# A change to a kernel

A Trainium2 kernel in Tile for eight cores. Each change is traced through the code before it is run; then its result is given, and at the end why.

## The inputs

From the reference program:

~~~python
kernel_name = 'mk_sandwich_d1_jaxref_r4_9d0476'
~~~

The reference program's inputs, by name, type and shape, before any split over the cores:

~~~text
L0_attn_x: bfloat16 [4, 1024, 256]
L0_attn_W_dq: bfloat16 [64, 256]
L0_attn_W_uq: bfloat16 [256, 64]
L0_attn_W_dkv: bfloat16 [64, 256]
L0_attn_W_uk: bfloat16 [256, 64]
L0_attn_W_uv: bfloat16 [256, 64]
L0_attn_W_o: bfloat16 [256, 256]
L0_ffn_Wg: bfloat16 [256, 8]
L0_ffn_gamma: bfloat16 [8, 256]
L0_ffn_beta: bfloat16 [8, 256]
L0_ffn_W1: bfloat16 [8, 256, 1024]
L0_ffn_b1: bfloat16 [8, 1024]
L0_ffn_W2: bfloat16 [8, 1024, 256]
L0_ffn_b2: bfloat16 [8, 256]
~~~

## The kernel

This version passes the check below.

~~~python
import itertools
import numpy as np
import ml_dtypes
import concourse.bass as bass
from concourse import mybir
F32 = mybir.dt.float32
BF16 = mybir.dt.bfloat16
F16 = mybir.dt.float16
ALU = mybir.AluOpType
ACTF = mybir.ActivationFunctionType
AX = mybir.AxisListType
def input_shard_spec():
    return {"L0_attn_x": (("core_a", "core_b"), None, None)}
def kernel(tc, ins, outs):
    nc = tc.nc
    out = outs[0]
    x = ins["L0_attn_x"]
    NE, D, FF = 8, 256, 1024
    C = 112
    p_idx = np.arange(128)
    blk_np = np.repeat((p_idx[:, None] // 16 == np.arange(8)[None, :])[:, :, None], 128, axis=2)
    blk_np = blk_np.reshape(128, 1024).astype(np.float16)
    dm = np.zeros((2, 128, 64), np.float32)
    for hh in range(2):
        dm[hh] = np.where(p_idx[:, None] <= 2 * np.arange(64)[None, :] + hh, 0.0, -60000.0)
    dm_np = dm.astype(np.float16)
    tri_np = (p_idx[:, None] < p_idx[None, :]).astype(np.float32)
    pack_np = np.concatenate(
        [tri_np, np.ones((128, 128)), np.tile(np.arange(1, C + 1)[None, :], (128, 1))],
        axis=1,
    ).astype(ml_dtypes.bfloat16)
    dmq_np = np.zeros((2, 128, 1792), np.float32)
    for hh in range(2):
        dmq_np[hh] = np.where(np.arange(1792)[None, :] - 768 <= 2 * p_idx[:, None] + hh, 0.0, -1e30)
    dmq_d = nc.inline_tensor(dmq_np.astype(ml_dtypes.bfloat16), name="c_dmq")
    pack_d = nc.inline_tensor(pack_np, name="c_pack")
    blk_d = nc.inline_tensor(blk_np, name="c_blk")
    dm_d = nc.inline_tensor(dm_np, name="c_dm")
    half = nc.sync.partition_id() % 2
    half_pe = nc.tensor.partition_id() % 2
    with tc.block(schedule_with_timeline_sim=True):
        with (
            tc.sbuf_pool(name="const", bufs=1) as cp,
            tc.sbuf_pool(name="work", bufs=2) as wp,
            tc.sbuf_pool(name="prob", bufs=4) as pp,
            tc.psum_pool(name="ps_s", bufs=2) as ps_s,
            tc.psum_pool(name="ps_o", bufs=1) as ps_o,
            tc.psum_pool(name="ps_m", bufs=1) as ps_m,
            tc.psum_pool(name="ps_f", bufs=2) as ps_f,
        ):
            x_sb = cp.tile([128, 8, 256], BF16, name="x_sb")
            x_own = cp.tile([128, 4, 256], BF16, name="x_own")
            xv = x[0].rearrange("(t p) c -> p t c", p=128)
            nc.sync.dma_start(out=x_sb[:, 0:2, :], in_=xv[:, 0:2, :])
            wdq = cp.tile([64, 256], BF16, name="wdq")
            wdkv = cp.tile([64, 256], BF16, name="wdkv")
            wuq = cp.tile([128, 2, 64], BF16, name="wuq")
            wuk = cp.tile([128, 2, 64], BF16, name="wuk")
            wuv = cp.tile([128, 2, 64], BF16, name="wuv")
            wo = cp.tile([128, 2, 256], BF16, name="wo")
            ident_t = cp.tile([128, 128], BF16, name="ident")
            ident = ident_t[:]
            pack = cp.tile([128, 256 + C], BF16, name="pack")
            tri = pack[:, 0:128]
            ones = pack[:, 128:256]
            iota1 = pack[:, 256 : 256 + C]
            blk = cp.tile([128, 8, 128], F16, name="blk")
            dmask = cp.tile([128, 64], F16, name="dmask")
            xo = x[0].rearrange("(j p h) c -> h p j c", p=128, h=2)
            nc.sync.dma_start(out=wdkv[:], in_=ins["L0_attn_W_dkv"][:])
            nc.sync.dma_start(out=wdq[:], in_=ins["L0_attn_W_dq"][:])
            nc.sync.dma_start(out=wuq[:], in_=ins["L0_attn_W_uq"][:].rearrange("(a p) l -> p a l", p=128))
            nc.sync.dma_start(out=wuk[:], in_=ins["L0_attn_W_uk"][:].rearrange("(a p) l -> p a l", p=128))
            nc.sync.dma_start(out=blk[:], in_=blk_d[:].rearrange("p (i q) -> p i q", i=8))
            nc.sync.dma_start(out=x_sb[:, 2:4, :], in_=xv[:, 2:4, :])
            nc.sync.dma_start(out=dmask[:], in_=dm_d[bass.ds(half, 1), :, :].squeeze(0))
            nc.sync.dma_start(out=wuv[:], in_=ins["L0_attn_W_uv"][:].rearrange("(a p) l -> p a l", p=128))
            nc.sync.dma_start(out=wo[:], in_=ins["L0_attn_W_o"][:].rearrange("(a p) l -> p a l", p=128))
            nhalf = cp.tile([128, 8], F32, name="nhalf")
            nc.gpsimd.memset(nhalf[:], -0.5)
            warm = cp.tile([128, 1], F32, name="warm")
            nc.scalar.activation(warm[:], nhalf[:, 0:1], ACTF.Exp)
            dcol = cp.tile([128, 128], F32, name="dcol")
            nc.gpsimd.iota(
                dcol[:], pattern=[[1, 128]], base=0, channel_multiplier=-1, allow_small_or_imprecise_dtypes=True
            )
            nc.vector.tensor_scalar(ident, dcol[:], 0.0, None, ALU.is_equal)
            wg = cp.tile([128, 2, 8], BF16, name="wg")
            nc.sync.dma_start(out=wg[:], in_=ins["L0_ffn_Wg"][:].rearrange("(a p) e -> p a e", p=128))
            vecs = cp.tile([128, 128], BF16, name="vecs")
            nc.gpsimd.memset(vecs[:], 0.0)
            nc.sync.dma_start(out=vecs[0:16, :], in_=ins["L0_ffn_gamma"][:].rearrange("e (a p) -> (e a) p", p=128))
            nc.sync.dma_start(out=vecs[16:32, :], in_=ins["L0_ffn_beta"][:].rearrange("e (a p) -> (e a) p", p=128))
            nc.sync.dma_start(out=vecs[32:96, :], in_=ins["L0_ffn_b1"][:].rearrange("e (a p) -> (e a) p", p=128))
            nc.sync.dma_start(out=vecs[96:112, :], in_=ins["L0_ffn_b2"][:].rearrange("e (a p) -> (e a) p", p=128))
            nc.sync.dma_start(out=x_sb[:, 4:8, :], in_=xv[:, 4:8, :])
            nc.sync.dma_start(out=x_own[:], in_=xo[bass.ds(half, 1), :, :, :].squeeze(0))
            nc.sync.dma_start(out=pack[:], in_=pack_d[:])
            w1 = cp.tile([128, NE, 2, FF], BF16, name="w1")
            w2 = cp.tile([128, NE, 8, D], BF16, name="w2")
            for e in range(NE):
                nc.sync.dma_start(out=w1[:, e], in_=ins["L0_ffn_W1"][e].rearrange("(a p) f -> p a f", p=128))
                nc.sync.dma_start(out=w2[:, e], in_=ins["L0_ffn_W2"][e].rearrange("(a p) d -> p a d", p=128))
            ident16 = cp.tile([128, 128], F16, name="ident16")
            nc.vector.tensor_scalar(ident16[:], dcol[:], 0.0, None, ALU.is_equal)
            v_aug = cp.tile([128, 8, 16, 17], BF16, name="v_aug")
            nc.gpsimd.memset(v_aug[:, :, :, 16:17], 1.0)
            def rpow(dst, src, eps):
                n = src.shape[-1]
                t = wp.tile([128, 8], F32, name="rp_t")
                nc.vector.tensor_scalar(t[:, 0:n], src, eps, None, ALU.add)
                nc.gpsimd.tensor_tensor(dst, t[:, 0:n], nhalf[:, 0:n], ALU.pow)
            with tc.high_priority(offset=-3000):
                wz = cp.tile([128, 128], BF16, name="wz")
                nc.vector.memset(wz[:], 0.0)
                wu = ps_o.tile([128, 128], F32, name="o")
                for _ in range(100):
                    nc.tensor.matmul(wu[:], lhsT=wz[:], rhs=wz[:], start=True, stop=True)
            wT = cp.tile([128, 2, 128], BF16, name="wT")
            pw = ps_f.tile([128, 2, 128], BF16, tag="f")
            for a in range(2):
                nc.tensor.transpose(pw[:, a, 0:64], wdq[:, a * 128 : (a + 1) * 128], ident[0:64, 0:64])
                nc.tensor.transpose(pw[:, a, 64:128], wdkv[:, a * 128 : (a + 1) * 128], ident[0:64, 0:64])
            nc.scalar.copy(wT[:], pw[:])
            wuqT = cp.tile([64, 2, 128], BF16, name="wuqT")
            pu = ps_f.tile([64, 2, 128], BF16, tag="f")
            for a in range(2):
                nc.tensor.transpose(pu[:, a, :], wuq[:, a, :], ident)
            nc.scalar.copy(wuqT[:], pu[:])
            z16 = cp.tile([64, 64], F16, name="z16")
            pz = ps_m.tile([64, 64], F32, tag="m")
            for a in range(2):
                nc.tensor.matmul(pz[:], lhsT=wuq[:, a, :], rhs=wuk[:, a, :], start=(a == 0), stop=(a == 1))
            nc.scalar.copy(z16[:], pz[:])
            mk = cp.tile([64, 256], F16, name="mk")
            pm = ps_f.tile([64, 256], F32, tag="f")
            nc.tensor.matmul(pm[:], lhsT=z16[:], rhs=wdq[:], start=True, stop=True)
            nc.scalar.copy(mk[:], pm[:])
            woT = cp.tile([128, 2, 256], BF16, name="woT")
            veff = cp.tile([64, 256], F16, name="veff")
            def prep_veff():
                pwo = ps_f.tile([128, 2, 256], BF16, tag="f")
                for a in range(2):
                    for b in range(2):
                        nc.tensor.transpose(pwo[:, a, b * 128 : (b + 1) * 128], wo[:, b, a * 128 : (a + 1) * 128], ident)
                nc.scalar.copy(woT[:], pwo[:])
                pv = ps_m.tile([64, 256], F32, tag="m")
                for a in range(2):
                    nc.tensor.matmul(pv[:], lhsT=wuv[:, a, :], rhs=woT[:, a, :], start=(a == 0), stop=(a == 1))
                nc.scalar.copy(veff[:], pv[:])
            vecT = cp.tile([128, 112], F32, name="vecT")
            b1T = cp.tile([128, 64], BF16, name="b1T")
            gbT = cp.tile([128, 2, 2, 8], F32, name="gbT")
            nb1 = cp.tile([128, 64], F32, name="nb1")
            def prep_vecs():
                pvt = ps_f.tile([128, 128], BF16, tag="f")
                nc.tensor.transpose(pvt[:], vecs[:], ident)
                nc.vector.tensor_copy(vecT[:], pvt[:, 0:112])
                nc.vector.tensor_copy(b1T[:], pvt[:, 32:96])
                nc.gpsimd.tensor_copy(gbT[:], vecT[:, 0:32].rearrange("p (n e a) -> p n a e", n=2, a=2))
                nc.gpsimd.tensor_scalar(nb1[:], vecT[:, 32:96], -1.0, 0.0, ALU.mult, ALU.add)
            kT = cp.tile([128, 2, 1024], F16, name="kT")
            qm_all = cp.tile([128, 4, 2, 8, 128], F16, name="qm_all")
            def prep(j):
                on_act = nc.scalar.copy
                on_dve = nc.vector.tensor_copy
                early = on_act if j < 2 else on_dve
                h = wp.tile([128, 2, 256], F16, name="h")
                mv = wp.tile([128, 2, 2], F32, name="mv")
                rs = wp.tile([128, 2], F32, name="rs")
                for u in range(2):
                    st = wp.tile([128, 6], F32, name="st")
                    nc.vector.bn_stats(out=st[:], in_=x_sb[:, 2 * j + u, :])
                    nc.vector.bn_aggr(out=mv[:, u, :], in_=st[:])
                rpow(rs[:], mv[:, :, 1], 1e-5)
                if j == 0:
                    for u in range(2):
                        nc.vector.tensor_scalar(
                            h[:, u, :], x_sb[:, 2 * j + u, :], mv[:, u, 0:1], rs[:, u : u + 1], ALU.subtract, ALU.mult
                        )
                else:
                    nmr = wp.tile([128, 2], F32, name="nmr")
                    nc.vector.scalar_tensor_tensor(nmr[:], mv[:, :, 0], -1.0, rs[:], ALU.mult, ALU.mult)
                    for u in range(2):
                        nc.gpsimd.tensor_scalar(
                            h[:, u, :], x_sb[:, 2 * j + u, :], rs[:, u : u + 1], nmr[:, u : u + 1], ALU.mult, ALU.add
                        )
                ph = ps_f.tile([128, 2, 256], F16, tag="f")
                for u in range(2):
                    for a in range(2):
                        nc.tensor.transpose(
                            ph[:, a, u * 128 : (u + 1) * 128], h[:, u, a * 128 : (a + 1) * 128], ident16[:]
                        )
                hT = wp.tile([128, 2, 256], F16, name="hT")
                if j < 2:
                    on_dve(hT[:, 0], ph[:, 0])
                    on_act(hT[:, 1], ph[:, 1])
                else:
                    on_dve(hT[:], ph[:])
                pc = ps_f.tile([64, 256], F32, tag="f")
                for a in range(2):
                    nc.tensor.matmul(pc[:], lhsT=wT[:, a, 64:128], rhs=hT[:, a, :], start=(a == 0), stop=(a == 1))
                pa = ps_m.tile([64, 128], F32, tag="m")
                for a in range(2):
                    own = hT[:, a, :].rearrange("p (q h) -> p q h", h=2)[:, :, bass.ds(half_pe, 1)]
                    nc.tensor.matmul(
                        pa[:], lhsT=wT[:, a, 0:64], rhs=own.rearrange("p q h -> p (q h)"), start=(a == 0), stop=(a == 1)
                    )
                ca = wp.tile([64, 256], F16, name="ca")
                on_dve(ca[:], pc[:])
                aq = wp.tile([64, 128], F16, name="aq")
                early(aq[:], pa[:])
                pq = ps_f.tile([128, 2, 128], F32, tag="f")
                for g in range(2):
                    nc.tensor.matmul(pq[:, g, :], lhsT=wuqT[:, g, :], rhs=aq[:], start=True, stop=True)
                pk = ps_f.tile([128, 2, 256], F32, tag="f")
                for g in range(2):
                    nc.tensor.matmul(pk[:, g, :], lhsT=mk[:, g * 128 : (g + 1) * 128], rhs=ca[:], start=True, stop=True)
                qT = wp.tile([128, 2, 128], F16, name="qT")
                for g in range(2):
                    on_dve(qT[:, g], pq[:, g])
                early(kT[:, 0, j * 256 : (j + 1) * 256], pk[:, 0, :])
                qm = qm_all[:, j]
                for g in range(2):
                    eng = nc.gpsimd if (j > 1 or (j == 1 and g == 1)) else nc.vector
                    eng.tensor_tensor(
                        qm[:, g], qT[:, g, :].unsqueeze(1).to_broadcast([128, 8, 128]), blk[:], ALU.mult
                    )
                    if g == 0:
                        early(kT[:, 1, j * 256 : (j + 1) * 256], pk[:, 1, :])
                if j == 0:
                    prep_veff()
                pvv = ps_m.tile([128, 2, 256], F32, tag="m")
                for u in range(2):
                    nc.tensor.matmul(pvv[:, u, :], lhsT=ca[:, u * 128 : (u + 1) * 128], rhs=veff[:], start=True, stop=True)
                on_act(v_aug[:, 2 * j : 2 * j + 2, :, 0:16], pvv[:].rearrange("p u (h d) -> p u h d", d=16))
            pend = [cp.tile([128, 16, 128], BF16, name=f"pend{i}") for i in range(2)]
            def attention(j, hook=None):
                qm = qm_all[:, j]
                o = ps_o.tile([128, 16, 17], F32, name="o")
                first = [True]
                chunks = [(kb, g) for kb in range(2 * j + 1) for g in range(2)] + [(2 * j + 1, None)]
                def scores(kb, g):
                    s = ps_s.tile([128, 2, 512], F32, name="s")
                    end = g is None
                    masked = kb >= 2 * j
                    for n in range(2):
                        gg = n if end else g
                        rhs = qm[:, gg, :, 64:128] if end else qm[:, gg, 4 * n : 4 * n + 4, :]
                        nc.tensor.matmul(
                            s[:, n, :],
                            lhsT=kT[:, gg, kb * 128 : (kb + 1) * 128],
                            rhs=rhs,
                            start=True,
                            stop=not masked,
                        )
                        if masked:
                            nh = 8 if end else 4
                            dst = s[:, n, :].rearrange("p (i q) -> p i q", i=nh)[:, :, 0:64]
                            nc.tensor.matmul(
                                dst,
                                lhsT=ident16[:],
                                rhs=dmask[:].unsqueeze(1).to_broadcast([128, nh, 64]),
                                start=False,
                                stop=True,
                            )
                    if not end:
                        p = pp.tile([128, 8, 128], BF16, name="p")
                        nc.scalar.activation(
                            p[:], s[:].rearrange("p a (i q) -> p (a i) q", q=128), ACTF.Exp, scale=0.25
                        )
                    else:
                        p = pend[j % 2]
                        nc.scalar.activation(
                            p[:, :, 64:128], s[:].rearrange("p a (i q) -> p (a i) q", q=64), ACTF.Exp, scale=0.25
                        )
                    return p
                def pvmm(kb, g, p, last):
                    heads = range(16) if g is None else range(8 * g, 8 * g + 8)
                    for n, hd in enumerate(heads):
                        nc.tensor.matmul(
                            o[:, hd, :],
                            lhsT=p[:, n, :],
                            rhs=v_aug[:, kb, hd, :],
                            start=first[0],
                            stop=last,
                            skip_group_check=True,
                        )
                        first[0] = False
                prev = None
                for c in chunks:
                    with tc.high_priority():
                        p = scores(*c)
                    if prev is not None:
                        pvmm(*prev, False)
                    if hook is not None:
                        hook()
                    prev = (*c, p)
                pvmm(*prev, True)
                return o
            x1 = cp.tile([128, 4, 256], F32, name="x1")
            xf = cp.tile([128, 4, 256], F32, name="xf")
            xh = cp.tile([128, 4, 256], F16, name="xh")
            cw16 = cp.tile([128, 4, 8], F16, name="cw16")
            mask = cp.tile([128, 4, 8], BF16, name="mask")
            oh = cp.tile([128, 4, NE, C], BF16, name="oh")
            iota8 = cp.tile([128, 8], F32, name="iota8")
            nc.gpsimd.iota(iota8[:], pattern=[[1, 8]], base=0, channel_multiplier=0, allow_small_or_imprecise_dtypes=True)
            rl_all = cp.tile([128, 4, 16], F32, name="rl_all")
            pos_all = cp.tile([128, 4, 8], BF16, name="pos_all")
            ehalf = cp.tile([128, 3], F32, name="ehalf")
            nc.gpsimd.memset(ehalf[:, 0:2], -0.5)
            nc.gpsimd.memset(ehalf[:, 2:3], 0.5)
            etile = cp.tile([128, 1], F32, name="etile")
            nc.gpsimd.memset(etile[:], float(np.e))
            def at(t, j):
                return t[:, j] if isinstance(j, int) else t[:, bass.ds(j, 1)].squeeze(1)
            def post(j, o, fb=None):
                x1j, xoj = at(x1, j), at(x_own, j)
                if fb is None:
                    rl, xfj, xhj, cwj = rl_all[:, j, :], xf[:, j, :], xh[:, j, :], cw16[:, j, :]
                else:
                    rl, xfj, xhj, cwj = fb
                nc.vector.reciprocal(rl, o[:, :, 16])
                y = wp.tile([128, 16, 16], F32, name="y")
                nc.vector.tensor_tensor(y[:], o[:, :, 0:16], rl.unsqueeze(2).to_broadcast([128, 16, 16]), ALU.mult)
                yf = y[:].rearrange("p h d -> p (h d)")
                st = wp.tile([128, 6], F32, name="st2")
                mv = wp.tile([128, 2], F32, name="mv2")
                rs = wp.tile([128, 1], F32, name="rs2")
                nc.vector.bn_stats(out=st[:], in_=yf)
                nc.vector.bn_aggr(out=mv[:], in_=st[:])
                rpow(rs[:], mv[:, 1:2], 1e-5)
                nc.vector.scalar_tensor_tensor(x1j, yf, rs[:, 0:1], xoj, ALU.mult, ALU.add)
                nsh = wp.tile([128, 1], F32, name="nsh")
                nc.vector.scalar_tensor_tensor(nsh[:], mv[:, 0:1], -1.0, rs[:], ALU.mult, ALU.mult)
                st1 = wp.tile([128, 6], F32, name="st3")
                mv1 = wp.tile([128, 2], F32, name="mv3")
                nc.vector.bn_stats(out=st1[:], in_=x1j)
                nc.vector.bn_aggr(out=mv1[:], in_=st1[:])
                vv = wp.tile([128, 3], F32, name="vv")
                pw3 = wp.tile([128, 3], F32, name="pw3")
                nc.vector.tensor_scalar(
                    vv[:, 1:3], mv1[:, 1:2].to_broadcast([128, 2]), 1.0 + 1e-6, 1e-11, ALU.mult, ALU.add
                )
                nc.vector.tensor_scalar(vv[:, 0:1], mv1[:, 1:2], 1e-5, None, ALU.add)
                nc.gpsimd.tensor_tensor(pw3[:], vv[:], ehalf[:], ALU.pow)
                r1 = pw3[:, 0:1]
                nc.vector.tensor_scalar(xhj, x1j, mv1[:, 0:1], pw3[:, 1:2], ALU.subtract, ALU.mult)
                rinv = wp.tile([128, 1], F32, name="rinv")
                nc.vector.tensor_tensor(rinv[:], r1, pw3[:, 2:3], ALU.mult)
                nmr = wp.tile([128, 1], F32, name="nmr1")
                nc.vector.scalar_tensor_tensor(nmr[:], mv1[:, 0:1], -1.0, r1, ALU.mult, ALU.mult)
                nc.gpsimd.tensor_scalar(xfj, x1j, r1, nmr[:, 0:1], ALU.mult, ALU.add)
                nc.gpsimd.tensor_scalar(x1j, x1j, 1.0, nsh[:, 0:1], ALU.mult, ALU.add)
                px = ps_m.tile([128, 2, 128], F16, tag="m")
                for a in range(2):
                    nc.tensor.transpose(px[:, a, :], xhj[:, a * 128 : (a + 1) * 128], ident16[:])
                xhT = wp.tile([128, 2, 128], F16, name="xhT")
                nc.vector.tensor_copy(xhT[:], px[:])
                pg = ps_m.tile([128, 8], F32, tag="m")
                for a in range(2):
                    nc.tensor.matmul(pg[:], lhsT=xhT[:, a, :], rhs=wg[:, a, :], start=(a == 0), stop=(a == 1))
                top = wp.tile([128, 8], F32, name="top")
                nc.vector.max(out=top[:], in_=pg[:])
                ix = wp.tile([128, 8], mybir.dt.uint32, name="ix")
                nc.vector.max_index(out=ix[:], in_max=top[:], in_values=pg[:])
                ixf = wp.tile([128, 2], F32, name="ixf")
                nc.vector.tensor_copy(ixf[:], ix[:, 0:2])
                m1 = wp.tile([128, 8], F32, name="m1")
                nc.vector.tensor_scalar(m1[:], iota8[:], ixf[:, 0:1], None, ALU.is_equal)
                if fb is None:
                    msk = mask[:, j, :]
                else:
                    msk_t = wp.tile([128, 8], BF16, name="msk_fb")
                    msk = msk_t[:]
                nc.vector.scalar_tensor_tensor(msk, iota8[:], ixf[:, 1:2], m1[:], ALU.is_equal, ALU.add)
                def weights():
                    dlt = wp.tile([128, 1], F32, name="dlt")
                    nc.vector.tensor_scalar(dlt[:], top[:, 1:2], top[:, 0:1], rinv[:, 0:1], ALU.subtract, ALU.mult)
                    ex = wp.tile([128, 1], F32, name="ex")
                    nc.gpsimd.tensor_tensor(ex[:], etile[:], dlt[:], ALU.pow)
                    wts = wp.tile([128, 2], F32, name="wts")
                    nc.vector.tensor_scalar(wts[:, 1:2], ex[:], 1.0, None, ALU.add)
                    nc.vector.reciprocal(wts[:, 0:1], wts[:, 1:2])
                    nc.vector.tensor_tensor(wts[:, 1:2], ex[:], wts[:, 0:1], ALU.mult)
                    m2 = wp.tile([128, 8], F32, name="m2")
                    nc.vector.tensor_scalar(m2[:], iota8[:], ixf[:, 1:2], wts[:, 1:2], ALU.is_equal, ALU.mult)
                    nc.vector.scalar_tensor_tensor(cwj, m1[:], wts[:, 0:1], m2[:], ALU.mult, ALU.add)
                if fb is not None:
                    weights()
                    return
                pr = ps_m.tile([128, 8], F32, tag="m")
                nc.tensor.matmul(pr[:], lhsT=tri, rhs=mask[:, j, :], start=True, stop=(j % 2 == 0))
                if j % 2 == 1:
                    nc.tensor.matmul(pr[:], lhsT=ones, rhs=mask[:, j - 1, :], start=False, stop=True)
                pos = pos_all[:, j, :]
                nc.vector.scalar_tensor_tensor(pos, pr[:], 1.0, mask[:, j, :], ALU.add, ALU.mult)
                for n in range(2):
                    nc.vector.tensor_tensor(
                        oh[:, j, 4 * n : 4 * n + 4],
                        iota1.unsqueeze(1).to_broadcast([128, 4, C]),
                        pos[:, 4 * n : 4 * n + 4].unsqueeze(2).to_broadcast([128, 4, C]),
                        ALU.is_equal,
                    )
                weights()
            b2p = cp.tile([8, 256], F16, name="b2p")
            def prep_b2():
                pb = ps_f.tile([128, 2, 8], F32, tag="f")
                for e in range(NE):
                    for a in range(2):
                        for f in range(8):
                            nc.tensor.matmul(
                                pb[:, a, e : e + 1],
                                lhsT=w2[:, e, f, a * 128 : (a + 1) * 128],
                                rhs=b1T[:, 8 * e + f : 8 * e + f + 1],
                                start=(f == 0),
                                stop=(f == 7),
                            )
                    yield
                bt = wp.tile([128, 2, 8], F16, name="bt")
                nc.vector.tensor_tensor(bt[:], pb[:], vecT[:, 96:112].rearrange("p (e a) -> p a e", a=2), ALU.add)
                pbt = ps_f.tile([8, 256], F16, tag="f")
                for a in range(2):
                    nc.tensor.transpose(pbt[:, a * 128 : (a + 1) * 128], bt[:, a, :], ident16[:])
                nc.vector.tensor_copy(b2p[:], pbt[:])
                yield
            acc = cp.tile([128, 4, 256], F32, name="acc")
            outb = cp.tile([128, 4, 256], BF16, name="outb")
            def ffn(j0, late):
                tiles = (j0, j0 + 1)
                def evac_copy(dst, src):
                    if late:
                        nc.scalar.copy(dst, src)
                    else:
                        nc.vector.tensor_copy(dst, src)
                xn = wp.tile([128, 2, NE, C], BF16, name="xn", bufs=1)
                if late:
                    xn_late[0] = xn
                for hf in range(2):
                    for a in range(2):
                        px = ps_f.tile([128, 4, C], F32, tag="f")
                        for n, j in enumerate(tiles):
                            nc.tensor.matmul(
                                px[:],
                                lhsT=xh[:, j, a * 128 : (a + 1) * 128],
                                rhs=oh[:, j, 4 * hf : 4 * hf + 4, :],
                                start=(n == 0),
                                stop=(n == 1),
                            )
                        if late and hf == 1:
                            for i in range(4):
                                e = 4 * hf + i
                                ga = vecT[:, 2 * e + a : 2 * e + a + 1]
                                be = vecT[:, 16 + 2 * e + a : 17 + 2 * e + a]
                                nc.scalar.activation(xn[:, a, e, :], px[:, i, :], ACTF.Identity, bias=be, scale=ga)
                        else:
                            gb = [
                                gbT[:, n, a, 4 * hf : 4 * hf + 4].unsqueeze(2).to_broadcast([128, 4, C])
                                for n in range(2)
                            ]
                            xg = wp.tile([128, 4, C], F32, name="xg")
                            nc.vector.tensor_tensor(xg[:], px[:], gb[0], ALU.mult)
                            nc.gpsimd.tensor_tensor(xn[:, a, 4 * hf : 4 * hf + 4, :], xg[:], gb[1], ALU.add)
                        yield
                oht = wp.tile([128, 2, NE, 128], BF16, name="oht", bufs=1)
                cwT = wp.tile([8, 2, 128], F16, name="cwT")
                pws = ps_f.tile([128, 8], F32, tag="f")
                for e in range(NE):
                    for n, j in enumerate(tiles):
                        nc.tensor.matmul(
                            pws[0:C, e : e + 1], lhsT=oh[:, j, e, :], rhs=cw16[:, j, e : e + 1], start=(n == 0), stop=(n == 1)
                        )
                wsl = wp.tile([128, 8], F32, name="wsl")
                nc.vector.tensor_copy(wsl[0:C, :], pws[0:C, :])
                for n, j in enumerate(tiles):
                    pt = ps_f.tile([128, NE, 128], BF16, tag="f")
                    for e in range(NE):
                        nc.tensor.transpose(pt[0:C, e, :], oh[:, j, e, :], ident)
                    evac_copy(oht[0:C, n], pt[0:C])
                    pct = ps_f.tile([8, 128], F16, tag="f")
                    nc.tensor.transpose(pct[:], cw16[:, j, :], ident16[:])
                    evac_copy(cwT[:, n, :], pct[:])
                    yield
                eo = wp.tile([128, NE, 256], BF16, name="eo", bufs=1)
                def mm1(e):
                    hT = wp.tile([128, 8, C], BF16, name="hT_ffn", bufs=3)
                    if late or e > 0:
                        pl = ps_s.tile([128, 2, 512], F32, name="s")
                        halves = [pl[:, hf, 0 : 4 * C].rearrange("p (f c) -> p f c", c=C) for hf in range(2)]
                    else:
                        halves = [None, None]
                    for hf in range(2):
                        ph = halves[hf]
                        if ph is None:
                            pht = ps_f.tile([128, 4, C], F32, tag="f")
                            ph = pht[:]
                        for i in range(4):
                            f = 4 * hf + i
                            for a in range(2):
                                nc.tensor.matmul(
                                    ph[:, i, :],
                                    lhsT=w1[:, e, a, f * 128 : (f + 1) * 128],
                                    rhs=xn[:, a, e, :],
                                    start=(a == 0),
                                    stop=(a == 1),
                                )
                        nc.vector.tensor_tensor(
                            hT[:, 4 * hf : 4 * hf + 4, :],
                            ph,
                            nb1[:, 8 * e + 4 * hf : 8 * e + 4 * hf + 4].unsqueeze(2).to_broadcast([128, 4, C]),
                            ALU.max,
                        )
                    return hT
                def mm2(e, hT):
                    po = ps_f.tile([128, 256], F32, tag="f")
                    for f in range(8):
                        nc.tensor.matmul(
                            po[0:C, :], lhsT=hT[:, f, :], rhs=w2[:, e, f, :], start=(f == 0), stop=(f == 7)
                        )
                    nc.scalar.activation(eo[0:C, e, :], po[0:C, :], ACTF.Copy, scale=wsl[0:C, e : e + 1])
                hT = mm1(0)
                for e in range(NE):
                    nxt = mm1(e + 1) if e + 1 < NE else None
                    yield
                    mm2(e, hT)
                    hT = nxt
                    yield
                for n, j in enumerate(tiles):
                    py = ps_f.tile([128, 256], F32, tag="f")
                    nc.tensor.matmul(py[:], lhsT=cwT[:, n, :], rhs=b2p[:], start=True, stop=False)
                    for e in range(NE):
                        nc.tensor.matmul(
                            py[:], lhsT=oht[0:C, n, e, :], rhs=eo[0:C, e, :], start=False, stop=(e == NE - 1)
                        )
                    nc.vector.tensor_tensor(acc[:, j, :], py[:], xf[:, j, :], ALU.add)
                    yield
            LO, HI = 2.0**-100, 2.0**110
            flag = cp.tile([128, 1], mybir.dt.int32, name="flag")
            xn_late = [None]
            def guard():
                ok = wp.tile([128, 96], BF16, name="ok", bufs=1)
                t = wp.tile([128, 64], F32, name="ok_t", bufs=1)
                rl = rl_all[:].rearrange("p j h -> p (j h)")
                nc.vector.tensor_scalar(t[:], rl, 1.0 / HI, None, ALU.is_ge)
                nc.vector.scalar_tensor_tensor(ok[:, 0:64], rl, 1.0 / LO, t[:], ALU.is_le, ALU.mult)
                nc.vector.tensor_scalar(
                    ok[:, 64:96], pos_all[:].rearrange("p j e -> p (j e)"), float(C), None, ALU.is_le
                )
                red = wp.tile([128, 1], BF16, name="ok_red", bufs=1)
                nc.vector.tensor_reduce(red[:], ok[:], AX.X, ALU.min)
                pf = ps_m.tile([128, 1], F32, tag="m")
                nc.tensor.matmul(pf[:], lhsT=ones, rhs=red[:], start=True, stop=True)
                nc.vector.tensor_scalar(flag[:], pf[:], 127.5, None, ALU.is_lt)
                return nc.values_load(flag[0:1, 0:1], min_val=0, max_val=1)
            def fallback():
                dmq = oh[:, 0:2].rearrange("p j e c -> p (j e c)")
                nc.sync.dma_start(out=dmq, in_=dmq_d[bass.ds(half, 1), :, :].squeeze(0))
                sm = x_sb[:].rearrange("p t c -> p (t c)").bitcast(F32)
                p = blk[:].rearrange("p i q -> p (i q)").bitcast(BF16)
                hTf = pend[0][:].rearrange("p (f b) c -> p f (b c)", b=2)[:, :, 0:128]
                qf = qm_all[:].rearrange("p j g i q -> p (j g i) q")
                oS = wp.tile([128, 16, 17], F32, name="oS", bufs=1)
                with tc.For_i(0, 4, 1) as j:
                    with tc.For_i(0, 8, 1) as i:
                        for g in range(2):
                            s = ps_s.tile([128, 1024], F32, name="s")
                            for c0 in (0, 512):
                                nc.tensor.matmul(
                                    s[:, c0 : c0 + 512],
                                    lhsT=qf[:, bass.ds(j * 16 + (g * 8 + i), 1), :].squeeze(1),
                                    rhs=kT[:, g, c0 : c0 + 512],
                                    start=True,
                                    stop=True,
                                )
                            nc.vector.tensor_tensor(sm, s[:], dmq[:, bass.ds(768 - j * 256, 1024)], ALU.add)
                            mx = wp.tile([128, 1], F32, name="mx_fb")
                            nc.vector.tensor_reduce(mx[:], sm, AX.X, ALU.max)
                            nmx = wp.tile([128, 1], F32, name="nmx_fb")
                            nc.vector.tensor_scalar(nmx[:], mx[:], -0.25, None, ALU.mult)
                            nc.scalar.activation(p, sm, ACTF.Exp, bias=nmx[:, 0:1], scale=0.25)
                            ppt = ps_f.tile([128, 8, 128], BF16, tag="f")
                            for b in range(8):
                                nc.tensor.transpose(ppt[:, b, :], p[:, b * 128 : (b + 1) * 128], ident)
                            pT = pp.tile([128, 8, 128], BF16, name="p")
                            nc.vector.tensor_copy(pT[:], ppt[:])
                            oh_ps = ps_m.tile([128, 17], F32, tag="m")
                            for b in range(8):
                                nc.tensor.matmul(
                                    oh_ps[:],
                                    lhsT=pT[:, b, :],
                                    rhs=v_aug[:, b, bass.ds(g * 8 + i, 1), :].squeeze(1),
                                    start=(b == 0),
                                    stop=(b == 7),
                                )
                            nc.vector.tensor_copy(oS[:, bass.ds(g * 8 + i, 1), :].squeeze(1), oh_ps[:])
                    rl = wp.tile([128, 16], F32, name="rl_fb")
                    xff = wp.tile([128, 256], F32, name="fin")
                    xhf = wp.tile([128, 256], F16, name="xh_fb")
                    cwb = wp.tile([128, 8], F16, name="cw_fb")
                    post(j, oS, (rl[:], xff[:], xhf[:], cwb[:]))
                    cwf = wp.tile([128, 8], F32, name="cwf_fb", bufs=1)
                    nc.vector.tensor_copy(cwf[:], cwb[:])
                    pct = ps_m.tile([8, 128], F16, tag="m")
                    nc.tensor.transpose(pct[:], cwb[:], ident16[:])
                    ct = wp.tile([8, 128], F16, name="ct_fb")
                    nc.vector.tensor_copy(ct[:], pct[:])
                    py = ps_f.tile([128, 256], F32, tag="f")
                    nc.tensor.matmul(py[:], lhsT=ct[:], rhs=b2p[:], start=True, stop=True)
                    nc.vector.tensor_tensor(at(acc, j), py[:], xff[:], ALU.add)
                    px = ps_m.tile([128, 2, 128], F16, tag="m")
                    for a in range(2):
                        nc.tensor.transpose(px[:, a, :], xhf[:, a * 128 : (a + 1) * 128], ident16[:])
                    xhT = wp.tile([128, 2, 128], F16, name="xhT")
                    nc.vector.tensor_copy(xhT[:], px[:])
                    with tc.For_i(0, NE, 1) as e:
                        xnf = wp.tile([128, 2, 128], BF16, name="xnf")
                        for a in range(2):
                            ga = vecT[:, bass.ds(2 * e + a, 1)]
                            be = vecT[:, bass.ds(16 + 2 * e + a, 1)]
                            nc.vector.tensor_scalar(xnf[:, a, :], xhT[:, a, :], ga, be, ALU.mult, ALU.add)
                        w1e = w1[:].rearrange("p e a f -> p (e a) f")
                        w2e = w2[:].rearrange("p e f d -> p (e f) d")
                        for f in range(8):
                            ph = ps_f.tile([128, 128], F32, tag="f")
                            for a in range(2):
                                nc.tensor.matmul(
                                    ph[:],
                                    lhsT=w1e[:, bass.ds(2 * e + a, 1), f * 128 : (f + 1) * 128].squeeze(1),
                                    rhs=xnf[:, a, :],
                                    start=(a == 0),
                                    stop=(a == 1),
                                )
                            nc.vector.tensor_scalar(hTf[:, f, :], ph[:], nb1[:, bass.ds(8 * e + f, 1)], None, ALU.max)
                        po = ps_f.tile([128, 256], F32, tag="f")
                        for f in range(8):
                            nc.tensor.matmul(
                                po[:],
                                lhsT=hTf[:, f, :],
                                rhs=w2e[:, bass.ds(8 * e + f, 1), :].squeeze(1),
                                start=(f == 0),
                                stop=(f == 7),
                            )
                        nc.vector.scalar_tensor_tensor(
                            at(acc, j), po[:], cwf[:, bass.ds(e, 1)], at(acc, j), ALU.mult, ALU.add
                        )
                nc.vector.tensor_copy(xf[:, 2:4, :], acc[:, 2:4, :])
                nc.vector.memset(cw16[:, 2:4, :], 0.0)
                nc.vector.memset(xn_late[0][:], 0.0)
            def final(j):
                st = wp.tile([128, 6], F32, name="st4")
                mv = wp.tile([128, 2], F32, name="mv4")
                rs = wp.tile([128, 1], F32, name="rs4")
                nc.vector.bn_stats(out=st[:], in_=acc[:, j, :])
                nc.vector.bn_aggr(out=mv[:], in_=st[:])
                rpow(rs[:], mv[:, 1:2], 1e-5)
                t = wp.tile([128, 256], F32, name="fin")
                nc.vector.tensor_scalar(t[:], acc[:, j, :], mv[:, 0:1], None, ALU.subtract)
                nc.vector.scalar_tensor_tensor(outb[:, j, :], t[:], rs[:, 0:1], x1[:, j, :], ALU.mult, ALU.add)
            every = [cp.tile([128, 8, 256], BF16, name=f"every{j}") for j in range(4)]
            def exchange(cc, j):
                cc.remote_dma_broadcast_einops(
                    every[j][:], outb[:, j, :], remote_sem=cc.sems[j], repeat="R p f -> S p R f"
                )
                cc.wait_inc(cc.sems[j], 16, acquire=[every[j][:]])
                eng = nc.sync if j % 2 == 0 else nc.scalar
                eng.dma_start(
                    out=out.rearrange("b (j p h) c -> j p b (h c)", p=128, h=2)[j],
                    in_=every[j][:].rearrange("p (b h) c -> p b (h c)", h=2),
                )
            prep(0)
            for t in pend:
                nc.gpsimd.memset(t[:, :, 0:64], 0.0)
            prep(1)
            o = attention(0)
            prep(2)
            prep(3)
            post(0, o)
            o = attention(1)
            prep_vecs()
            post(1, o)
            o2 = attention(2)
            post(2, o2)
            o3 = attention(3)
            with tc.high_priority():
                post(3, o3)
                bad = guard()
            for _ in prep_b2():
                pass
            early, late = ffn(0, False), ffn(2, True)
            for _ in range(22):
                next(early)
            for _ in range(4):
                next(late)
            for _ in early:
                pass
            with tc.If(bad):
                fallback()
            with tc.collective(replica_groups=[list(range(8))], shared_outs=[t[:] for t in every], sems=4) as cc:
                final(0)
                exchange(cc, 0)
                final(1)
                exchange(cc, 1)
                for _ in late:
                    pass
                final(2)
                exchange(cc, 2)
                final(3)
                exchange(cc, 3)
~~~

## The check

Each version is built for the chip and then run in the instruction-level simulator with its race detector on. The run must end, and the outputs must be finite and agree with the reference within bounds. A version can fail by a data race, a semaphore race, a deadlock, NaN or inf, wrong values, a read of memory that it has not written, or a refusal by the build. The simulator fills memory that was never written with NaN and refuses most reads of bytes that still belong to an earlier tile. Tile gives a tile its slot at its first write; tiles of one tag take their slots in the order in which the code first writes them, while other ready work may be reordered; a deadlock over slots is found when the kernel is built.

## Change 1, to the kernel above

~~~diff
--- before.py
+++ after.py
@@ -222,7 +222,7 @@
                 early(kT[:, 0, j * 256 : (j + 1) * 256], pk[:, 0, :])
                 qm = qm_all[:, j]
                 for g in range(2):
-                    eng = nc.gpsimd if (j > 1 or (j == 1 and g == 1)) else nc.vector
+                    eng = nc.gpsimd if (j > 0 and g == 1) else nc.vector
                     eng.tensor_tensor(
                         qm[:, g], qT[:, g, :].unsqueeze(1).to_broadcast([128, 8, 128]), blk[:], ALU.mult
                     )
@@ -289,8 +289,7 @@
                         first[0] = False
                 prev = None
                 for c in chunks:
-                    with tc.high_priority():
-                        p = scores(*c)
+                    p = scores(*c)
                     if prev is not None:
                         pvmm(*prev, False)
                     if hook is not None:
@@ -435,8 +434,6 @@
                     else:
                         nc.vector.tensor_copy(dst, src)
                 xn = wp.tile([128, 2, NE, C], BF16, name="xn", bufs=1)
-                if late:
-                    xn_late[0] = xn
                 for hf in range(2):
                     for a in range(2):
                         px = ps_f.tile([128, 4, C], F32, tag="f")
@@ -448,7 +445,7 @@
                                 start=(n == 0),
                                 stop=(n == 1),
                             )
-                        if late and hf == 1:
+                        if late and hf == 0 and a == 1:
                             for i in range(4):
                                 e = 4 * hf + i
                                 ga = vecT[:, 2 * e + a : 2 * e + a + 1]
@@ -463,7 +460,7 @@
                             nc.vector.tensor_tensor(xg[:], px[:], gb[0], ALU.mult)
                             nc.gpsimd.tensor_tensor(xn[:, a, 4 * hf : 4 * hf + 4, :], xg[:], gb[1], ALU.add)
                         yield
-                oht = wp.tile([128, 2, NE, 128], BF16, name="oht", bufs=1)
+                oht = wp.tile([128, 2, NE, 128], BF16, name="oht", bufs=2)
                 cwT = wp.tile([8, 2, 128], F16, name="cwT")
                 pws = ps_f.tile([128, 8], F32, tag="f")
                 for e in range(NE):
@@ -482,7 +479,9 @@
                     nc.tensor.transpose(pct[:], cw16[:, j, :], ident16[:])
                     evac_copy(cwT[:, n, :], pct[:])
                     yield
-                eo = wp.tile([128, NE, 256], BF16, name="eo", bufs=1)
+                eo = wp.tile([128, NE, 256], BF16, name="eo", bufs=2)
+                if late:
+                    late_tiles.extend((xn, wsl, cwT, eo))
                 def mm1(e):
                     hT = wp.tile([128, 8, C], BF16, name="hT_ffn", bufs=3)
                     if late or e > 0:
@@ -537,7 +536,7 @@
                     yield
             LO, HI = 2.0**-100, 2.0**110
             flag = cp.tile([128, 1], mybir.dt.int32, name="flag")
-            xn_late = [None]
+            late_tiles = []
             def guard():
                 ok = wp.tile([128, 96], BF16, name="ok", bufs=1)
                 t = wp.tile([128, 64], F32, name="ok_t", bufs=1)
@@ -645,8 +644,8 @@
                             at(acc, j), po[:], cwf[:, bass.ds(e, 1)], at(acc, j), ALU.mult, ALU.add
                         )
                 nc.vector.tensor_copy(xf[:, 2:4, :], acc[:, 2:4, :])
-                nc.vector.memset(cw16[:, 2:4, :], 0.0)
-                nc.vector.memset(xn_late[0][:], 0.0)
+                for t in late_tiles:
+                    nc.vector.memset(t[:], 0.0)
             def final(j):
                 st = wp.tile([128, 6], F32, name="st4")
                 mv = wp.tile([128, 2], F32, name="mv4")
@@ -674,11 +673,11 @@
             prep(1)
             o = attention(0)
             prep(2)
-            prep(3)
             post(0, o)
             o = attention(1)
             prep_vecs()
             post(1, o)
+            prep(3)
             o2 = attention(2)
             post(2, o2)
             o3 = attention(3)
@@ -690,7 +689,7 @@
             early, late = ffn(0, False), ffn(2, True)
             for _ in range(22):
                 next(early)
-            for _ in range(4):
+            for _ in range(11):
                 next(late)
             for _ in early:
                 pass
~~~

### Trace

1. The hunks in order.
 - `prep`: `eng` becomes `nc.gpsimd if (j > 0 and g == 1) else nc.vector`. It touches `qm_all`, `qT`, `blk`.
 - `attention`: `tc.high_priority()` is dropped around `scores`. It touches tags `s`, `p`.
 - `ffn`: `xn_late[0] = xn` goes. The ScalarE affine moves from `hf == 1` to `hf == 0 and a == 1`.
 - `oht` and `eo` go from `bufs=1` to `bufs=2`. `late_tiles` collects `xn, wsl, cwT, eo`.
 - `fallback`: the `cw16` memset goes and the four late tiles are zeroed.
 - `prep(3)` moves behind `post(1, o)`.
 - The late generator gets 11 steps before the If, not 4.

2. The `eng` choice. j=0 uses VectorE twice; j=1..3 use VectorE for g=0 and GpSimd for g=1. The operands `qT`, `blk`, `qm` are all SBUF, start at partition 0 and are F16. GpSimd is barred from PSUM, as the Trainium skill's PSUM page says, and none is here. Each g writes its own `qm[:, g]`. Closed.

3. Priority in `attention`. The calls still trace `scores(c)` before `pvmm(prev)`. Tag `s` has 2 slots, and each `s` is read by one Exp. Tag `p` has 4 slots, with at most two live here. Dependencies are tracked whatever the priority, so only timing changes.

4. `prep(3)` moved. Does something read `kT`, `qm_all` or `v_aug` of j=3 too early? `attention(0)` has kb 0..1; `attention(1)` has kb 0..3, which end at column 512 of `kT`, from `prep(0)` and `prep(1)`; `attention(2)` has kb 0..5, which end at 768, from `prep(2)`. Only `attention(3)`, kb 0..7, and `fallback` need `prep(3)`, and both come later. `x_sb[:, 4:8, :]` is loaded early on. Tags `m` and `f` turn over in code order, and `o` of `attention(1)` is read by `post(1, o)` beforehand. Closed.

5. ScalarE affine at hf=0, a=1: e=0..3, columns `2*e+1` = 1,3,5,7 of gamma and 17,19,21,23 of beta in `vecT`. These match `gbT[:, n, 1, 0:4]`, built from `"p (n e a) -> p n a e"`. For hf=1 the VectorE branch takes `gbT[:, n, a, 4:8]`. Every (a, e) of `xn` is still written once. Closed.

6. Generator counts. Each `ffn` yields 4 times for `xn`, 2 for `oht`, 16 for the experts and 2 for `acc`. Early at 22 has finished `mm2(7)`, with its two `acc` steps left. Late steps 1..4 write `xn`; 5 and 6 write `oht`, `cwT`; 7 does `mm1(0)`, `mm1(1)`; 8 `mm2(0)`; 9 `mm1(2)`; 10 `mm2(1)`; 11 `mm1(3)`.

7. Does late wait for a slot that early still holds? Late's first writes of `oht`, `eo`, `cwT`, `wsl` come before early's `py` matmuls read early's copies. With one slot, late `oht` would wait on reads traced after it. The new `bufs=2` gives late its own slot, and `cwT`, `wsl` already have 2 from `wp`. `xn` has one, but early's last read of it was `mm1(7)`, before. `hT_ffn` has three: early's are all consumed, and late holds two (e=2, e=3) at the pause. No PSUM tile of late remains unread at that point. Closed.

8. The fallback. `for t in late_tiles` runs at trace time after step 7 of late, so four tiles are in the list. The removed `cw16` zeroing: late's `pws` and `pct` have read `cw16` by step 6, so zeroing `wsl` and `cwT` replaces it. For e=0,1 `eo` becomes 0; for e=2..7 the scale is 0. `py` adds 0 and `acc` gets `xf`, copied from the fallback's result. If hT of e=2,3 held NaN, 0 times NaN would be NaN; that needs a taken branch with non-finite data, which the printed lines do not establish. `oh[:, 0:2]` is overwritten by `dmq`, while late reads `oh[:, 2:4]`, and early is finished. Closed for finite data.

9. Space. `oht` is 2*8*128*2 = 4096 bytes per partition and `eo` 8*256*2 = 4096, so the growth is 8192. The total must be added up; tiles are padded to 32 bytes per partition.
 - `const`: `x_sb` 4096, `x_own` 2048, `wdq`/`wdkv` 1024, `wuq`/`wuk`/`wuv` 768, `wo` 1024, `ident` 256, `pack` 736, `blk` 2048, `dmask` 128: 12128. `nhalf`, `warm`, `dcol`, `wg`, `vecs`: 864, to 12992. `w1` and `w2` 65536, to 78528. `ident16` 256, `v_aug` 4352, `wz` 256, to 83392. `wT`, `wuqT`, `z16`, `mk`, `woT`, `veff` 3200, to 86592. `vecT`, `b1T`, `gbT`, `nb1` 960, to 87552. `kT` 4096, `qm_all` 16384, `pend` 8192, to 116224. `x1`, `xf`, `xh` 10240, `cw16`, `mask` 128, `oh` 7168, to 133760. `iota8`, `rl_all`, `pos_all`, `ehalf`, `etile` 416, `b2p` 512, `acc` 4096, `outb` 2048, `flag` 32, `every` 16384: 157248.

10. `work`, two slots each. `rp_t` 32, `h` 1024, `mv`/`rs`/`st`/`nmr` 128, `hT` 1024, `ca` 512, `aq` 256, `qT` 512, `y` 1024: 4512. Ten small tiles of `post` 320, `xhT` 512, `top`/`ix`/`ixf`/`m1`/`msk_fb` 160, `dlt`/`ex`/`wts`/`m2` 128, `bt` 32: 5664. `xg` 1792, `cwT` 512, `wsl` 32, `fin` 1024, `xnf` 512: 9536. `mx_fb`, `nmx_fb`, `rl_fb` 128, `xh_fb` 512, `cw_fb` 32, `ct_fb` 256, `st4`/`mv4`/`rs4` 96: 10560. Twice that is 21120.
 - Own counts, before: `xn` 3584, `oht` 4096, `eo` 4096, `ok` 192, `ok_t` 256, `ok_red` 32, `oS` 1088, `cwf_fb` 32, `hT_ffn` 3*1792 = 5376: 18752. After: 26944.
 - `prob`: 4*2048 = 8192.

11. Before: 157248 + 21120 + 18752 + 8192 = 205312. After: 213504. The Trainium skill's SBUF page gives 224 KiB per partition less a 16 KiB DMA-descriptor scratch, about 208 KiB, which is 212992. The old kernel fits with 7680 left; the new one is 512 bytes over. All pools are open together, and every tag, including those of `fallback`, is traced, so nothing is returned. Without the padding the total would be about 212290 and fit by about 700, so the margin is thin and rests on the 32-byte rule.

12. Weighing. Order, slots and values close in steps 2 to 8, with a non-finite fallback as a remote second concern. The one count that does not close is space: 8192 bytes added where 7680 remained. That would be met at the build, before any run. The forecast is a refusal for lack of SBUF, with real doubt because the excess is only 512 bytes.

Verdict before the run: the build refuses it (chance of passing: 40 in 100).

### Result

The version was refused by the build.

~~~text
ValueError: Not enough space for pool "prob" with 8 kb per partition, max_allocated=0 in MemoryType.SB. There was 7.34375 kb per partition left
Pool allocated at kernel.py:57
~~~

## Trying a fix

Step 11 found this fault: pool "prob" asks for 8 kb and 7.34375 kb, or 7520 bytes, is left, so 672 bytes are missing where the trace counted 512. One `p` slot fewer supplies 2048 bytes and keeps both slots of `oht` and `eo`.

~~~diff
--- before.py
+++ after.py
@@ -43,5 +43,5 @@
             tc.sbuf_pool(name="const", bufs=1) as cp,
             tc.sbuf_pool(name="work", bufs=2) as wp,
-            tc.sbuf_pool(name="prob", bufs=4) as pp,
+            tc.sbuf_pool(name="prob", bufs=3) as pp,
             tc.psum_pool(name="ps_s", bufs=2) as ps_s,
             tc.psum_pool(name="ps_o", bufs=1) as ps_o,
~~~

Three `p` slots take 6144 bytes of the 7520 left, which leaves 1376. In `attention` a new `p` waits for the `pvmm` three chunks back, traced earlier, so no slot cycle arises; `fallback` reads each `pT` before the next. The risks are an uncounted later allocation and a taken fallback in which non-finite `hT` of e=2,3 meets a zero scale. Both look smaller than the space gained. Chance of passing: 85 in 100.

The patched version passed the check.

The run confirms that the space fits and that three `p` slots pass; the patched version was not run on a chip. The patch cures the fault for the check. It gives up one slot of `p`. No run tested the other hunks alone. Taking `hT_ffn` from `bufs=3` to 2 would free 1792 bytes, more than the 672 missing, and `mm1` and `mm2` keep at most two live; that was not tried.

## Why change 1 failed

What decides the case is that a pool has to fit in what the pools opened before it leave, which the build's message shows; the limit of roughly 208 KiB is the Trainium skill's SBUF page's. The passing kernel has the same `prob` line, but there `oht` and `eo` had one slot each, so 7520 + 8192 = 15712 bytes were left before it, enough for its 8192.

The hand sum takes 205312 for `const` and `work` from 212992 and leaves 7680. The build leaves 160 bytes less, and no printed line explains them.

On a chip. The build refuses this version, so no program exists and nothing reaches a chip.

The trace in hindsight. Step 11 decided it, on the sums of steps 9 and 10, whose tile counts recount correctly. Its margin is off: "7680 left" should be 7520 by the message, and "512 bytes over" should be 672. Step 12 repeats both as "7680 remained" and "only 512 bytes". Step 7 is wrong to count `wsl` among the tiles that early's `py` matmuls read: its last read in early is in `mm2(7)`, traced earlier, which changes nothing here. Step 11's doubt over padding is real: without it the sum before `prob` would be 204098, leaving 8894, or 8734 after the unexplained 160, and `prob` would have fitted. The non-finite fallback of step 8 is also in the patched version, which passed; no printed line shows a run that takes that branch with non-finite data.

To carry over. When a change adds tiles or slots, add up every pool that is open at once, padded tile by tile, and compare with the roughly 208 KiB per partition before looking at order. A margin under a kilobyte can be eaten by bytes that no printed tile shows.
